# A change to a kernel

A Trainium2 kernel in raw Bass. Each change is traced through the code before it is run; then its result is given, and at the end why.

## The inputs

From the reference program:

~~~python
kernel_name = 'mk_xattn_ffn_d1_seqx_r4_3e3110'
~~~

The reference program's inputs, by name, type and shape:

~~~text
x: float32 [1, 2048, 256]
ctx_1024: float32 [1, 1601, 256]
L0_xattn_Wq: float32 [256, 256]
L0_xattn_bq: float32 [256]
L0_xattn_Wk: float32 [256, 256]
L0_xattn_bk: float32 [256]
L0_xattn_Wv: float32 [256, 256]
L0_xattn_bv: float32 [256]
L0_xattn_Wo: float32 [256, 256]
L0_xattn_bo: float32 [256]
L0_ffn_W_in: float32 [256, 1024]
L0_ffn_b_in: float32 [1024]
L0_ffn_W_out: float32 [1024, 256]
L0_ffn_b_out: float32 [256]
~~~

## The kernel

This version passes the check below. Parts that the changes do not touch are left out, as marked.

~~~python
import concourse.bass as bass
from concourse import mybir
from contextlib import ExitStack
import numpy as np
T = 2048
TC = 1601
D = 256
FF = 1024
NA, NB = 128, 16
NS, NG, NJ = 64, 16, 4
NM = 32
TOPK = int(2 * np.log(T))
AF = TC // NB
NC = 112
def shape_tables():
    a, b = np.arange(NA), np.arange(NB)
    F = np.zeros((NA, NS, 2))
    for s in range(NS):
        F[:, s, 0] = np.cos(2 * np.pi * ((s * a) % NA) / NA)
        F[:, s, 1] = -np.sin(2 * np.pi * ((s * a) % NA) / NA)
    F[:, 0, 1] = 1.0 - 2.0 * (a % 2)
    U = np.zeros((NS, NM, NB, 2))
    V = np.zeros((NS, NM, NB, 2))
    sign = np.ones((NS, NM))
    for s in range(NS):
        for m in range(NM):
            k, part = m // 2, m % 2
            if s:
                f, w = s + NA * k, 2
            elif k == 0:
                f, w, part, src = (T // 2) * part, 1, 0, 0
            elif k < 8:
                f, w, src = NA * k, 2, 0
            else:
                f, w, src = NA // 2 + NA * (k - 8), 2, 1
            th = 2 * np.pi * ((f * b) % T) / T
            c, n = np.cos(th), -np.sin(th)
            if s:
                U[s, m, :, 0], U[s, m, :, 1] = (c, -n) if part == 0 else (n, c)
            else:
                U[s, m, :, src] = c if part == 0 else n
            V[s, m] = U[s, m] * w / T
            if part:
                sign[s, m] = 1.0 if f > T // 2 else -1.0
    P = V * (sign / D)[:, :, None, None]
    UR, UI, W = np.zeros_like(U), np.zeros_like(U), np.zeros_like(V)
    for m in range(NM):
        UR[:, m], UI[:, m] = U[:, m - m % 2], U[:, m - m % 2 + 1]
        W[:, m] = -V[:, m + 1] if m % 2 == 0 else V[:, m - 1]
# ... lines 50 to 55 stand in the diff
        "F": F.reshape(NA, 128),
        "IB": np.tile(np.concatenate([ind[:, 1].ravel(), ind[:, 0].ravel(), ind[0, :, :].ravel()])[None], (128, 1)),
# ... lines 58 to 73 stand in the diff
        at[k] = (pos, pos + x.shape[1])
        pos += x.shape[1]
    return np.concatenate(list(out.values()), 1).astype(np.float32), at
def build(nc, x, ctx_in, wqT, wkT, wvT, wo, winT, wout, cols, rows, tab, out, at):
    f32, bf16, f16 = mybir.dt.float32, mybir.dt.bfloat16, mybir.dt.float16
    ALU, ACT, AX = mybir.AluOpType, mybir.ActivationFunctionType, mybir.AxisListType
    MAGIC = 12582912.0
    TAKEN = -3.3e38
    NCONST = tab.shape[1]
    es = ExitStack()
    with es:
# ... lines 85 to 90 left out
        xh = slot(2)
        xt = slot(3)
        BU = slot(4, 2048).rearrange("p (g c) -> p g c", g=NG)
        NM_ = slot(4, 2048, 2048).rearrange("p (g c) -> p g c", g=NG)
        BUT = slot(6, 2048).rearrange("p (g c) -> p g c", g=NG)
        MIX = slot(6, 2048, 2048).rearrange("p (g c) -> p g c", g=NG)
        ct = slot(5)
        steps = slot(4, 2048, 2048)
        yn = slot(6)
        qt = slot(7)
# ... lines 101 to 107 left out
        def sb(name, shape, dt=f32):
            return es.enter_context(nc.sbuf_tensor(name, shape, dt))
        tabs = sb("tabs", [128, NCONST])
        def tb(name, p=128):
            return tabs[0:p, at[name][0]:at[name][1]]
        def tb3(name):
            return tb(name).rearrange("p (g c) -> p g c", g=NG)
        wqT_s, wkT_s, wvT_s, wo_s = (slot(6, 512, 512 * i).rearrange("p (h n) -> p h n", h=2) for i in range(4))
        wqk, wvo = sb("wqk", [128, 2, D]), sb("wvo", [128, 2, D])
        dcr = sb("dcr", [128, 2, 32])
        qrow = sb("qrow", [1, 32])
        bvo = sb("bvo", [128, D])
        bvb = slot(6, 256, 2304).rearrange("p (h n) -> p h n", h=2)
        winq = sb("winq", [128, 2, FF], bf16)
        woutq = sb("woutq", [128, 8, D], f16)
        colv = sb("colv", [128, 16])
        rowv = sb("rowv", [128, D])
        scr = sb("scr", [128, 4, 1024])
        scr16 = scr[:].rearrange("p n c -> p (n c)").bitcast(mybir.dt.int16)\
                      .rearrange("p (n c two) -> p n c two", n=4, two=2)[:, :, :, 0]
        winq_t = wraw[:, 0:1024].bitcast(bf16).rearrange("p (f d) -> p f d", f=8)
        wtmp = scr[:, 3, 0:2 * D].rearrange("p (n c) -> p n c", n=2)
# ... lines 130 to 138 stand in the diff
            return sm[0:p, sq[0] - n:sq[0]]
        eps, one, posM, negM, mhalf, ve = *(small(1) for _ in range(5)), small(4)
        wqb = small(2)
        st = small(96).rearrange("p (b k) -> p b k", b=NB)
# ... lines 143 to 149 stand in the diff
        cand = scr[0:NB, 2, 0:256]
        left = scr[0:NB, 2, 256:256 + 128]
        left2 = scr[:, 2, 512:512 + 256]
        r1, r2 = small(16), small(16)
        wx, wm, wom = small(8), small(8), small(8)
        rf, hrf, wg, rwg = small(8), small(8), small(1), small(1)
        ss1, ss2 = small(8), small(8)
        ym, hm, am, yb, hb = small(4), small(17), small(1), small(1), small(1)
        ysc, hsc, sc1, sc2 = small(1), small(1), small(8), small(1)
        a1, a2, a3 = small(1, 1), small(1, 1), small(1, 1)
        ones = sb("ones", [128, 128])
        inv = sb("inv", [1, 128])
        identb = sb("identb", [128, 128], bf16)
        ps = es.enter_context(nc.psum_tensor("ps", [128, 8, 512], f32))
        def sem(name):
            return es.enter_context(nc.semaphore(name))
        names = ("ld_F ld_ib ld_wqk ld_tab ld_wv ld_win ld_wout ld_col ld_row "
                 "pe dve_link act_link pool_const bu_ready z_a z_d bt_zero x2b_ready nz_ready "
                 "xh_a xh_d steps_1 steps_ready dc_zero qt_ready wqk_ready wqb_ready dc_ready wvo_ready bvo_ready bvb_ready gram_a gram_d ab_ready own_ready "
                 "ss1_ready ss2_ready wt_ready woutq_ready mean_ready cand_ready v16_ready ex_ready eq_ready wn_ready "
                 "w1_ready vh_ready mix_ready bt_ready w2_ready nm_ready os_a os_d tr_a x2_ready sd_ready "
# ... lines 171 to 173 left out
        S = {n: sem(n) for n in names}
        ld_ctx = [sem(f"ld_ctx{i}") for i in range(4)]
        ld_half = [sem(f"ld_half{i}") for i in range(2)]
        ld_xs = [sem(f"ld_x{i}") for i in range(4)]
# ... lines 178 to 186 stand in the diff
            order += [("IV", i), ("TR", i + 2)]
        order += [("IV", 6), ("IV", 7), ("WB", 0), ("WB", 1)]
        for i in range(0, 8, 2):
            order += [("TY", i), ("TY", i + 1), ("HT", 1 + i // 2)]
        order += [("AM1", 0), ("AM2", 0), ("HT", 5)]
        order += [("M1", i) for i in range(8)] + [("WG1", 0)] + [("M1", i) for i in range(8, 16)] + [("WG2", 0)]
        order += [("M1", i) for i in range(16, 32)] + [("HT", 6), ("HM1", 0), ("HM2", 0), ("HT", 7)]
        order += [("M2", i) for i in range(8)]
        nth = {u: n for n, u in enumerate(order)}
        emptied = {
            "HT": lambda i: [],
            "CD": lambda i: [(S["ct_ready"], i + 1)],
            "GG": lambda i: [(S["wqk_ready"], 1)],
            "SM": lambda i: [(S["dc_ready"], 1)],
            "XD": lambda i: [(S["xt_a" if i % 2 == 0 else "xt_d"], i // 2 + 1)],
            "QP": lambda i: [(S["qt_ready"], i + 1)],
# ... lines 203 to 209 stand in the diff
            "MX": lambda i: [(S["mix_ready"], i + 1)],
            "WG1": lambda i: [(S["wg_ready"], 1)],
            "WG2": lambda i: [(S["rf_ready"], 1)],
            "WB": lambda i: [(S["winq_ready"], i + 1)],
            "TM": lambda i: [(S["cand_ready"], 1)],
            "BC": lambda i: [(S["v16_ready"], 1)],
            "EQ": lambda i: [(S["wn_ready"], 1)],
            "W1": lambda i: [(S["w1_ready"], 1)],
            "W2": lambda i: [(S["w2_ready"], 2)],
# ... lines 219 to 239 left out
        def bank(stage, i):
            return ps[:, nth[stage, i] % 8, :]
        def filled(eng, stage, i):
            eng.wait_ge(S["pe"], nth[stage, i] + 1)
        def take_bank(pe, stage, i):
            n = nth[stage, i]
            if n >= 8:
                prev, k = order[n - 8]
                for s, v in emptied[prev](k):
                    pe.wait_ge(s, v)
            return bank(stage, i)
        block = es.enter_context(nc.Block())
        @block.sync
        def _(sp):
            c3 = ctx_in.rearrange("(a b) d -> a (b d)", b=NB)
            sp.dma_start(tb("F"), tab[:, at["F"][0]:at["F"][1]]).then_inc(S["ld_F"], 16)
# ... lines 256 to 261 left out
            sp.dma_start(tb("IB"), tab[:, at["IB"][0]:at["IB"][1]]).then_inc(S["ld_ib"], 16)
# ... lines 263 to 265 left out
            sp.dma_start(wvT_s, wvT.rearrange("(h p) n -> p h n", p=128)).then_inc(S["ld_wv"], 16)
            sp.dma_start(wo_s, wo.rearrange("(h p) n -> p h n", p=128)).then_inc(S["ld_wv"], 16)
            sp.dma_start(tabs[:, at["UT"][0]:NCONST], tab[:, at["UT"][0]:NCONST]).then_inc(S["ld_tab"], 16)
            sp.dma_start(rowv[:], rows[0:1, :].to_broadcast([128, D])).then_inc(S["ld_row"], 16)
# ... lines 270 to 287 left out
        def _(pool):
# ... lines 289 to 294 left out
            g.memset(ones[:], 1.0).then_inc(S["ones_ready"], 1)
# ... lines 296 to 303 left out
            g.memset(qrow[:], 0.0).then_inc(S["dc_zero"], 1)
            g.memset(BU, 0.0).then_inc(S["pool_const"], 1)
            pool.wait_ge(S["ld_ib"], 16)
            s4 = steps.rearrange("p (s b r) -> p b s r", b=NB, r=2)
            g.tensor_copy(s4[:, 1:NB], tb("IB")[:, 0:128].rearrange("p (s r) -> p s r", r=2).unsqueeze(1).to_broadcast([128, NB - 1, NS, 2]))\
             .then_inc(S["steps_1"], 1)
            g.tensor_copy(s4[:, 0], tb("IB")[:, 128:256].rearrange("p (s r) -> p s r", r=2)).then_inc(S["steps_ready"], 1)
            pool.wait_ge(S["ld_tab"], 16)
            g.tensor_copy(identb[:], tb("I")).then_inc(S["identb_ready"], 1)
# ... lines 313 to 319 left out
            for k in range(3):
# ... lines 321 to 329 left out
                g.tensor_scalar(nmr[:, q], nmr[:, q], -1.0, None, ALU.mult).then_inc(S["rs2_ready"], 1)
                pool.wait_ge(S["rs2_ready"], k + 1)
                b = 4 * k + 3
                g.tensor_scalar(yn[:, 256 * b:256 * b + 256], xs[:, 256 * b:256 * b + 256], rs[:, b:b + 1], nmr[:, b:b + 1],
                                ALU.mult, ALU.add).then_inc(S["y_p"], 1)
            pool.wait_ge(S["ld_row"], 16)
            pool.wait_ge(S["yq_ready"], 4)
            g.tensor_tensor(x3, x3, rowv[:].unsqueeze(1).to_broadcast([128, NB, D]), ALU.add).then_inc(S["x2b_ready"], 1)
            pool.wait_ge(S["hsc_ready"], 1)
            for n in POOL_ROUNDS:
                pool.wait_ge(S["hq_ready"], n - 3)
                g.tensor_scalar(scr[:, n % 4, :], piece(H, n), hsc, MAGIC, ALU.mult, ALU.add).then_inc(S["hu_p"], 1)
# ... lines 342 to 349 left out
        def _(act):
            a = nc.scalar
            linked = [0]
            def link(ins_):
                linked[0] += 1
                ins_.then_inc(S["act_link"], 1)
                act.wait_ge(S["act_link"], linked[0])
# ... lines 357 to 359 left out
            for i in range(8):
                filled(act, "CD", i)
                a.copy(spread(ct, i % 2, i // 2), bank("CD", i).rearrange("p (b s r) -> p b s r", b=4, r=2)).then_inc(S["ct_ready"], 1)
            x3 = xs.rearrange("p (b d) -> p b d", b=NB)
            xh3 = xh.rearrange("p (b d) -> p b d", b=NB)
            y3 = yn.rearrange("p (b d) -> p b d", b=NB)
            filled(act, "GG", 0)
            a.copy(wqk[:].rearrange("p h n -> p (h n)"), bank("GG", 0)).then_inc(S["wqk_ready"], 1)
            filled(act, "SM", 0)
            sm_ = bank("SM", 0)
            a.copy(wqb, sm_[:, 0:2]).then_inc(S["wqb_ready"], 1)
            act.wait_ge(S["dc_zero"], 1)
            for k in range(2):
                a.mul(dcr[:, k, 0:32:2], sm_[:, 2 + k:3 + k].to_broadcast([128, NB]), float(NA))
            a.mul(qrow[0:1, 0:32:2], sm_[0:1, 4:5].to_broadcast([1, NB]), float(NA)).then_inc(S["dc_ready"], 1)
# ... lines 375 to 384 left out
            act.wait_ge(S["ld_tab"], 16)
            for j in range(NJ):
                q = slice(32 * j, 32 * j + 32)
                a.copy(BU[q, :, q], tb3("UT")[q]).then_inc(S["bu_ready"], 1)
            for i in range(0, 8, 2):
                filled(act, "XD", i)
                a.copy(spread(xt, 0, i // 2), bank("XD", i).rearrange("p (b s r) -> p b s r", b=4, r=2)).then_inc(S["xt_a"], 1)
            win3 = wraw[:, 0:2048].rearrange("p (f d) -> p f d", f=8)
            wou3 = wraw[:, 2048:4096].rearrange("p (f d) -> p f d", f=8)
            def quantise(w3, scales, to, f):
                for k in range(2):
                    ins_ = a.activation(wtmp[:, k], w3[:, f + k, :], ACT.Identity, bias=posM, scale=scales[:, f + k:f + k + 1])
                link(ins_)
                for k in range(2):
                    ins_ = a.activation(to[:, f + k, :], wtmp[:, k], ACT.Identity, bias=negM)
                link(ins_)
                return ins_
            filled(act, "WVO", 0)
            a.copy(wvo[:].rearrange("p h n -> p (h n)"), bank("WVO", 0)).then_inc(S["wvo_ready"], 1)
            filled(act, "BVO", 0)
            a.copy(bvo[:], bank("BVO", 0)[:, 0:D]).then_inc(S["bvo_ready"], 1)
            filled(act, "GR", 0)
            a.copy(gram[:, 0:8, :], bank("GR", 0)[:, 0:256].rearrange("p (g c) -> p g c", g=8)).then_inc(S["gram_a"], 1)
            act.wait_ge(S["ss1_ready"], 1)
            for f in range(0, 8, 2):
                quantise(win3, ss1, winq_t, f)
            a.copy(warm[:, 1:2], one).then_inc(S["wt_ready"], 1)
            act.wait_ge(S["bt_zero"], 1)
            for j in range(NJ):
# ... lines 414 to 425 stand in the diff
                for i in units:
                    filled(act, "MX", i)
                    a.copy(MIX[:, 4 * i:4 * i + 4, :].rearrange("p g c -> p (g c)"), bank("MX", i)).then_inc(S["mix_ready"], 1)
            def place(h):
                act.wait_ge(S["nm_c"], h + 1)
                gs = slice(8 * h, 8 * h + 8)
                for j in (0, 1):
                    q = slice(32 * j, 32 * j + 32)
                    ins_ = a.copy(NM_[q, gs, q], pr1[q, gs])
# ... lines 435 to 438 left out
            for i in range(0, 8, 2):
                if i == 4:
                    mixed(2, 3)
                filled(act, "OO", i)
                ins_ = a.copy(spectrum(0, i // 2), bank("OO", i).rearrange("p (s b r) -> p b s r", b=NB, r=2))
# ... lines 444 to 449 left out
            def transposed(k):
                for i in (2 * k, 2 * k + 1):
                    filled(act, "TY", i)
                    a.copy(qt.rearrange("p (h t) -> p h t", h=2)[:, :, 256 * i:256 * i + 256],
                           bank("TY", i).rearrange("p (h t) -> p h t", h=2)).then_inc(S["yt_ready"], 1)
# ... lines 455 to 459 left out
            def turned(i):
                filled(act, "TR", i)
                a.copy(ct[:, 512 * i:512 * i + 512], bank("TR", i)).then_inc(S["tr_a"], 1)
# ... lines 463 to 468 left out
            for i in range(2):
                filled(act, "WB", i)
                a.copy(winq[:, i, :], bank("WB", i).bitcast(bf16)).then_inc(S["winq_ready"], 1)
# ... lines 472 to 482 left out
            yt3 = qt.rearrange("p (h t) -> p h t", h=2)
# ... lines 484 to 489 left out
            for n in range(32):
                c, f = n // 8, n % 8
                filled(act, "M1", n)
                a.activation(H[:, f, 512 * c:512 * c + 512], bank("M1", n), ACT.Gelu,
                             bias=colv[:, 6 + f:7 + f], scale=sc1[:, f:f + 1]).then_inc(S["h_ready"], 1)
            act.wait_ge(S["hsc_ready"], 1)
            def rounded(n):
                if n >= 4:
                    act.wait_ge(S["hq_ready"], n - 3)
                a.activation(scr[:, n % 4, :], piece(H, n),
# ... lines 500 to 511 left out
        def _(dve):
            v = nc.vector
            linked = [0]
            def link(ins_):
                linked[0] += 1
                ins_.then_inc(S["dve_link"], 1)
# ... lines 518 to 536 stand in the diff
                for b in range(8 * k + 6, 8 * k + 8):
                    ins_ = v.tensor_scalar(xh3[:, b, :], x3[:, b, :], mv[:, b, 0:1], rs[:, b:b + 1], ALU.subtract, ALU.mult)
                ins_.then_inc(S["xh_d"], 1)
            dve.wait_ge(S["ld_col"], 16)
            v.tensor_copy(bvb, colv[:, 4:6].unsqueeze(2).to_broadcast([128, 2, 128])).then_inc(S["bvb_ready"], 1)
# ... lines 542 to 550 left out
            def projected(i):
                h, c = i // 4, i % 4
                filled(dve, "QP", i)
                v.scalar_tensor_tensor(out=qt[:, h * 2048 + c * 512:h * 2048 + c * 512 + 512], in0=steps[:, 512 * c:512 * c + 512],
                                       scalar=wqb[:, h:h + 1], in1=bank("QP", i), op0=ALU.mult, op1=ALU.add).then_inc(S["qt_ready"], 1)
# ... lines 556 to 574 left out
            link(v.tensor_reduce(wx, win3, AX.X, ALU.max, apply_absolute_value=True))
            link(v.tensor_scalar(wx, wx, 1e-8, None, ALU.max))
            link(v.reciprocal(ss1, wx))
            v.tensor_scalar(ss1, ss1, 127.0, None, ALU.mult).then_inc(S["ss1_ready"], 1)
            for k in range(1, 8, 2):
# ... lines 580 to 590 stand in the diff
            link(v.tensor_scalar(wom, wom, 1e-8, None, ALU.max))
# ... lines 592 to 607 stand in the diff
            tm = bank("TM", 0)[0:NB, 0:128]
            link(v.max(m16[:, 0:8], tm))
            link(v.match_replace(left, m16[:, 0:8], tm, TAKEN))
# ... lines 611 to 617 stand in the diff
            link(v.match_replace(left2, v16[:, 0:8], bc, TAKEN))
            v.max(v16[:, 8:16], left2).then_inc(S["v16_ready"], 1)
            dve.wait_ge(S["v16_ready"], 1)
            last_v = v16[:, TOPK - 1:TOPK]
            link(v.tensor_scalar(eq, mean, last_v, None, ALU.is_equal))
# ... lines 623 to 639 stand in the diff
                gs = slice(8 * h, 8 * h + 8)
                v.tensor_tensor(pr1[:, gs], w2[:, gs], tb3("UR")[:, gs], ALU.mult)
                v.tensor_tensor(pr2[:, gs], w2[:, gs], tb3("UI")[:, gs], ALU.mult).then_inc(S["w2_ready"], 1)
                dve.wait_ge(S["w2_ready"], h + 1)
                v.tensor_reduce(r1[:, gs], pr1[:, gs], AX.X, ALU.add)
                link(v.tensor_reduce(r2[:, gs], pr2[:, gs], AX.X, ALU.add))
                v.tensor_tensor(pr1[:, gs], tb3("V")[:, gs], r1[:, gs].unsqueeze(2).to_broadcast([128, 8, 32]), ALU.mult)
                link(v.tensor_tensor(pr2[:, gs], tb3("W")[:, gs], r2[:, gs].unsqueeze(2).to_broadcast([128, 8, 32]), ALU.mult))
                v.tensor_tensor(pr1[:, gs], pr1[:, gs], pr2[:, gs], ALU.add).then_inc(S["nm_c"], 1)
                dve.wait_ge(S["nm_c"], h + 1)
                for j in (2, 3):
# ... lines 651 to 659 stand in the diff
                if i == 1:
                    ins_.then_inc(S["z_d"], 1)
                    dve.wait_ge(S["z_d"], 1)
                    ins_ = v.tensor_scalar(constant_bin(1), constant_bin(1), colv[:, 15:16], None, ALU.add)
                ins_.then_inc(S["os_d"], 1)
            y3 = yn.rearrange("p (b d) -> p b d", b=NB)
            def statistics(k):
                for i in (2 * k, 2 * k + 1):
                    filled(dve, "IV", i)
                    v.tensor_tensor(xs[:, 512 * i:512 * i + 512], bank("IV", i), xs[:, 512 * i:512 * i + 512], ALU.add)\
# ... lines 670 to 682 left out
            def normalise(k):
                for b in range(4 * k + ACT_SHARE[k], 4 * k + 4):
                    ins_ = v.tensor_scalar(y3[:, b, :], x3[:, b, :], mv[:, b, 0:1], rs[:, b:b + 1], ALU.subtract, ALU.mult)
                ins_.then_inc(S["y_d"], 1)
            def largest(k):
# ... lines 688 to 692 left out
                return v.tensor_reduce(ym[:, k:k + 1], y3[:, 4 * k:4 * k + 4, :].rearrange("p b d -> p (b d)"), AX.X,
# ... lines 694 to 704 left out
            v.reduce_max(am, ym, AX.X).then_inc(S["am_ready"], 1)
            filled(dve, "AM1", 0)
            v.reduce_max(a2, bank("AM1", 0)[0:1, 0:128], AX.X).then_inc(S["a1_ready"], 1)
            filled(dve, "AM2", 0)
            link(v.tensor_scalar(yb, bank("AM2", 0)[:, 0:1], 1e-8 / 32767.0, None, ALU.max))
# ... lines 710 to 713 left out
            def y_round(c):
                v.tensor_scalar(scr[:, c, :].rearrange("p (h t) -> p h t", h=2), yt3[:, :, 512 * c:512 * c + 512],
                                ysc, MAGIC, ALU.mult, ALU.add).then_inc(S["yu_ready"], 1)
# ... lines 717 to 724 left out
            v.tensor_scalar(sc1, wx, yb, None, ALU.mult).then_inc(S["ysc_ready"], 1)
# ... lines 726 to 729 left out
            for n in range(16):
                c, f = n // 4, 2 * (n % 4)
                if n == 4:
                    filled(dve, "WG1", 0)
                    v.reduce_max(a1, bank("WG1", 0)[0:1, 0:128], AX.X).then_inc(S["wg_ready"], 1)
                if n == 8:
# ... lines 736 to 738 left out
                    v.tensor_scalar(rf, wom, rwg, None, ALU.mult).then_inc(S["rf_ready"], 1)
# ... lines 740 to 744 left out
            v.reduce_max(am, hm, AX.X).then_inc(S["hm_ready"], 1)
            filled(dve, "HM1", 0)
            v.reduce_max(a3, bank("HM1", 0)[0:1, 0:128], AX.X).then_inc(S["ha_ready"], 1)
# ... lines 748 to 750 left out
            v.tensor_scalar(hrf, rf, hsc, None, ALU.mult).then_inc(S["hsc_ready"], 1)
            def rounded(n):
                if n >= 4:
                    dve.wait_ge(S["hq_ready"], n - 3)
                v.tensor_scalar(scr[:, n % 4, :], piece(H, n), hsc, MAGIC, ALU.mult, ALU.add).then_inc(S["hu_d"], 1)
            def low(n):
# ... lines 757 to 760 left out
                v.scalar_tensor_tensor(out=part, in0=scr16[:, n % 4, :], scalar=rf[:, f:f + 1], in1=piece(Hhi, n),
                                       op0=ALU.mult, op1=ALU.subtract).then_inc(S["hq_ready"], 1)
# ... lines 763 to 780 left out
        def _(pe):
            t = nc.tensor
            F = tb("F")
            def done(ins_):
                ins_.then_inc(S["pe"], 1)
            def keep_clock(i, n):
                o = take_bank(pe, "HT", i)
                for _ in range(n):
                    last = t.matmul(o[:, 0:256], ones[:].bitcast(bf16)[:, 0:128], ones[:].bitcast(bf16), start=True, stop=True)
                done(last)
# ... lines 791 to 793 left out
            for i in range(8):
# ... lines 795 to 797 left out
                o = take_bank(pe, "CD", i)
                for k in range(4):
# ... lines 800 to 802 left out
                    last = t.matmul(o[:, 128 * k:128 * k + 128], cx[0:NC, 256 * b + 128 * h:256 * b + 128 * h + 128],
                                    F[0:NC, :], start=True, stop=True)
                done(last)
            pe.wait_ge(S["ld_wqk"], 32)
            o = take_bank(pe, "GG", 0)
            for h in range(2):
                for k in range(2):
                    last = t.matmul(o[:, 256 * h:256 * h + 256], wkT_s[:, k, 128 * h:128 * h + 128], wqT_s[:, k, :],
                                    start=(k == 0), stop=(k == 1))
            done(last)
            pe.wait_ge(S["ld_col"], 16)
            o = take_bank(pe, "SM", 0)
# ... lines 815 to 818 left out
            for h in range(2):
                for k in range(2):
                    t.matmul(o[:, 2 + h:3 + h], wkT_s[:, k, 128 * h:128 * h + 128], colv[:, 2 + k:3 + k],
                             start=(k == 0), stop=(k == 1))
# ... lines 823 to 836 stand in the diff
                h, c = i // 4, i % 4
                o = take_bank(pe, "QP", i)
                for k in range(2):
                    last = t.matmul(o, wqk[:, k, 128 * h:128 * h + 128], ct[:, 2048 * k + 512 * c:2048 * k + 512 * c + 512],
                                    start=(k == 0), stop=(k == 1))
                done(last)
            for i in range(8):
# ... lines 844 to 848 left out
                o = take_bank(pe, "XD", i)
                for k in range(4):
                    b = 4 * bq + k
                    last = t.matmul(o[:, 128 * k:128 * k + 128], xh[:, 256 * b + 128 * h:256 * b + 128 * h + 128],
                                    F, start=True, stop=True)
# ... lines 854 to 931 stand in the diff
                    pe.wait_ge(S["nm_a"], i // 2 + 1)
                    o = take_bank(pe, "MX", i)
                    for m in range(4):
                        g = 4 * i + m
                        last = t.matmul(o[:, 128 * m:128 * m + 128], BUT[:, g, :], NM_[:, g, :], start=True, stop=True)
                    done(last)
# ... lines 938 to 944 stand in the diff
                        g = 4 * q + m
                        last = t.matmul(o[:, 128 * m:128 * m + 128], xh[:, 256 * g + 128 * h:256 * g + 128 * h + 128], MIX[:, g, :],
                                        start=True, stop=True)
                    done(last)
            def turn(i):
                o = take_bank(pe, "TR", i)
                for m in range(2):
                    for h in range(2):
                        c0 = 2048 * h + 128 * (2 * i + m)
                        last = t.transpose(o[:, 256 * m + 128 * h:256 * m + 128 * h + 128], cx[:, c0:c0 + 128], tb("I"))
                done(last)
            def inverse(i):
                pe.wait_ge(S["tr_a"], i + 1)
                done(t.matmul(take_bank(pe, "IV", i), tb("FT"), ct[:, 512 * i:512 * i + 512], start=True, stop=True))
# ... lines 959 to 966 stand in the diff
            pe.wait_ge(S["os_a"], 4)
            pe.wait_ge(S["os_d"], 4)
            turn(0)
            turn(1)
# ... lines 971 to 977 left out
            for h in range(2):
                o = take_bank(pe, "WB", h).bitcast(bf16)
                for f in range(8):
                    last = t.transpose(o[:, 128 * f:128 * f + 128], winq_t[:, f, 128 * h:128 * h + 128], identb[:])
                done(last)
            for i in range(8):
# ... lines 984 to 988 left out
                o = take_bank(pe, "TY", i)
                for h in range(2):
                    for m in range(2):
                        b = 2 * i + m
                        last = t.transpose(o[:, 256 * h + 128 * m:256 * h + 128 * m + 128],
                                           yn[:, 256 * b + 128 * h:256 * b + 128 * h + 128], tb("I"))
                done(last)
# ... lines 996 to 998 left out
            o = take_bank(pe, "AM1", 0)
            done(t.transpose(o[0:1, 0:128], am, tb("I")))
            pe.wait_ge(S["a1_ready"], 1)
            o = take_bank(pe, "AM2", 0)
            done(t.matmul(o[:, 0:1], inv[:], a2, start=True, stop=True))
            keep_clock(5, 8)
            pe.wait_ge(S["winq_ready"], 2)
            def hidden_units(n, count, c, f):
                o = [take_bank(pe, "M1", n + k) for k in range(count)]
                for h in range(2):
                    pe.wait_ge(S["yhi_ready"], h + 1 if c == 0 else c + 2)
                    for k in range(count):
                        fs = slice(128 * (f + k), 128 * (f + k) + 128)
                        t.matmul(o[k], winq[:, h, fs], yhi[:, h, 512 * c:512 * c + 512], start=(h == 0), stop=False)
                pe.wait_ge(S["yq_ready"], c + 1)
                for k in range(count):
                    for h in range(2):
                        fs = slice(128 * (f + k), 128 * (f + k) + 128)
                        last = t.matmul(o[k], winq[:, h, fs], ylo[:, h, 512 * c:512 * c + 512], start=False, stop=(h == 1))
# ... lines 1018 to 1042 left out
            for c in range(2):
# ... lines 1044 to 1064 left out
                for k in range(8):
                    product(o, k, Hhi[:, 7], c, 7)
                    last = product(o, k, Hlo8[:, 3], c, 7, stop=(k % 2 == 1))
# ... lines 1068 to 1075 left out
    tab, at = shape_tables()
# ... lines 1077 to 1093 left out
~~~

## The check

Each version is built for the chip and then run in the instruction-level simulator with its race detector on. The run must end, and the outputs must be finite and agree with the reference within bounds. A version can fail by a data race, a semaphore race, a deadlock, NaN or inf, wrong values, a read of memory that it has not written, or a refusal by the build. The simulator fills memory that was never written with NaN and refuses most reads of bytes that still belong to an earlier tile. The race detector takes semaphore waits and drains, with what follows from them, as order. Queue order serves between TensorE's matmuls and transposes, except in the row-tile case below; on another engine it does not order a compute instruction's write after an earlier compute instruction's read, whatever the distance. It also counts as data races, when nothing orders them, two engines on one PSUM bank and 32-partition quadrant, reads included; two matmuls from different row tiles of one tiling mode into one bank and quadrant; and two Pool instructions in which different Q7 cores both read or both write the same 16 partitions, the cores being counted from each operand's start partition. A wait on an engine's compute instruction covers its earlier compute instructions. Most reads of SBUF or PSUM bytes last written under another tensor's name are refused, padding included.

## Change 1, to the kernel above

~~~diff
--- before.py
+++ after.py
@@ -50,6 +50,10 @@
     UR[0, 1], UI[0, 0:2], W[0, 0:2] = U[0, 1], 0, 0
     rows = [AF + 1 if x < TC - AF * NB else AF for x in range(NB)]
     ind = np.stack([F[0:rows[x]].sum(0) for x in range(NB)], 1)
+    def quartered(x):
+        y = np.zeros((4, 32) + x.shape[1:])
+        y[:, 0:NG] = x.reshape((4, 4, NJ) + x.shape[1:]).swapaxes(1, 2).reshape((4, NG) + x.shape[1:])
+        return y.reshape((128,) + x.shape[1:])
     def by_row(x):
         return x.reshape(NG, NJ, NM, 32).transpose(1, 2, 0, 3).reshape(128, -1)
     out = {
@@ -58,16 +62,16 @@
         "UT": U.reshape(NG, NJ, NM, 32).transpose(1, 3, 0, 2).reshape(128, -1),
         "IND": ind.reshape(NG, 128).T,
         "U": by_row(U), "P": by_row(P),
-        "FR": np.concatenate([F.reshape(NA, NG, NJ, 2).transpose(2, 1, 3, 0).reshape(NS, 256), np.zeros((64, 256))], 0),
-        "J": np.kron(np.eye(NJ), np.ones((NM, NG))),
-        "JT": np.concatenate([np.kron(np.eye(NJ), np.ones((NG, NM))), np.zeros((64, 128))], 0),
-        "G": np.concatenate([np.tile(np.eye(NG), (NJ, 1)), np.zeros((64, NG))], 0),
+        "FR": quartered(F.transpose(1, 2, 0).reshape(NS, 256)),
+        "J": np.concatenate([np.kron(np.eye(NJ), np.ones((NM, 4))), np.zeros((128, NG))], 1),
+        "JT": quartered(np.kron(np.ones((NG, 1)), np.kron(np.eye(NJ), np.ones((1, NM))))),
+        "G": quartered(np.kron(np.tile(np.eye(4), (4, 1)), np.ones((NJ, 1)))),
         "UR": by_row(UR), "UI": by_row(UI), "V": by_row(V), "W": by_row(W),
         "FT": F.transpose(1, 2, 0).reshape(128, NA),
         "I": np.eye(128),
         "L": np.triu(np.ones((128, 128)), 1),
         "DK": np.concatenate([np.kron(np.eye(NB), np.ones((1, NB))), np.zeros((112, 256))], 0),
-        "FS": F.reshape(NA, NG, NJ, 2).transpose(0, 3, 2, 1).reshape(NA, 128),
+        "FS": quartered(F.transpose(1, 2, 0)).transpose(2, 1, 0).reshape(NA, 256),
     }
     at, pos = {}, 0
     for k, x in out.items():
@@ -130,9 +134,9 @@
         gram = scr[:, 0, 0:512].rearrange("p (g c) -> p g c", g=NG)
         pr1 = scr[:, 0, 512:1024].rearrange("p (g c) -> p g c", g=NG)
         pr2 = scr[:, 1, 0:512].rearrange("p (g c) -> p g c", g=NG)
-        own = scr[0:NS, 1, 512:1024]
-        ins = sb("ins", [NS, NM])
-        sm = sb("sm", [128, 705])
+        own = scr[:, 1, 512:512 + 128]
+        ins = sb("ins", [128, NM])
+        sm = sb("sm", [128, 721])
         sq = [0]
         def small(n, p=128):
             sq[0] += n
@@ -143,7 +147,7 @@
         mv = small(32).rearrange("p (b k) -> p b k", b=NB)
         sd, rs, nt, nmr = small(16), small(16), small(16), small(16)
         warm = small(2)
-        ab, mean, ex, wn, eq, pre, gone = (small(16) for _ in range(7))
+        ab, mean, ex, wn, eq, pre, gone, above = (small(16) for _ in range(8))
         negmx, zr, rz, eqrow, neq = (small(1) for _ in range(5))
         m16 = small(16, NB)
         v16, exv, eqv = small(16), small(16), small(16)
@@ -178,9 +182,10 @@
         order = []
         order += [("HT", 0)] + [("CD", i) for i in range(8)] + [("GG", 0), ("SM", 0)]
         order += [("QP", i) for i in range(8)] + [("XD", i) for i in range(8)]
-        order += [("WVO", 0), ("BVO", 0), ("GR", 0), ("GR", 1), ("VP", 0), ("UU", 0), ("VP", 1), ("IN", 0)]
-        order += [("ME", 0), ("TM", 0), ("VP", 2), ("BC", 0), ("VP", 3), ("EQ", 0), ("W1", 0), ("W2", 0)]
-        order += [("VP", 4), ("VP", 5), ("MX", 0), ("MX", 1), ("VP", 6), ("VP", 7)]
+        order += [("WVO", 0), ("BVO", 0), ("VP", 0), ("GR", 0), ("VP", 1), ("VP", 2), ("GR", 1), ("UU", 0), ("VP", 3), ("UU", 1)]
+        order += [("VP", 4), ("IN", 0), ("VP", 5), ("ME", 0), ("TM", 0), ("VP", 6), ("VP", 7), ("BC", 0), ("VP", 8), ("VP", 9)]
+        order += [("EQ", 0), ("VP", 10), ("W1", 0), ("W2", 0)] + [("VP", i) for i in range(11, 15)]
+        order += [("MX", 0), ("MX", 1), ("VP", 15)]
         order += [("OO", i) for i in range(4)] + [("MX", 2), ("MX", 3)]
         order += [("OO", i) for i in range(4, 8)] + [("TR", 0), ("TR", 1)]
         for i in range(6):
@@ -203,7 +208,7 @@
             "GR": lambda i: [(S["gram_d" if i else "gram_a"], 1)],
             "WVO": lambda i: [(S["wvo_ready"], 1)],
             "BVO": lambda i: [(S["bvo_ready"], 1)],
-            "UU": lambda i: [(S["ab_ready"], 1)],
+            "UU": lambda i: [(S["ab_ready"], i + 1)],
             "VP": lambda i: [(S["vh_ready"], i + 1)],
             "IN": lambda i: [(S["own_ready"], 1)],
             "ME": lambda i: [(S["mean_ready"], 1)],
@@ -414,12 +419,14 @@
                 q = slice(32 * j, 32 * j + 32)
                 a.copy(BUT[q, :, q], tb3("U")[q]).then_inc(S["bt_ready"], 1)
             a.activation(warm[:, 0:1], one, ACT.Exp)
+            act.wait_ge(S["ss2_ready"], 1)
+            for f in range(0, 4, 2):
+                quantise(wou3, ss2, woutq, f)
             act.wait_ge(S["v16_ready"], 1)
             link(a.mul(negmx, v16[:, 0:1], -1.0))
             a.activation(exv[:, 0:TOPK], v16[:, 0:TOPK], ACT.Exp, bias=negmx, accum_out=zr)
             a.activation(ex, mean, ACT.Exp, bias=negmx).then_inc(S["ex_ready"], 1)
-            act.wait_ge(S["ss2_ready"], 1)
-            for f in range(0, 8, 2):
+            for f in range(4, 8, 2):
                 quantise(wou3, ss2, woutq, f)
             a.copy(warm[:, 1:2], one).then_inc(S["woutq_ready"], 1)
             def mixed(*units):
@@ -518,19 +525,15 @@
                 dve.wait_ge(S["dve_link"], linked[0])
             x3 = xs.rearrange("p (b d) -> p b d", b=NB)
             xh3 = xh.rearrange("p (b d) -> p b d", b=NB)
-            def vproj(i):
-                filled(dve, "VP", i)
-                for k in range(2):
-                    gg = 2 * i + k
-                    ins_ = v.scalar_tensor_tensor(out=xh[:, 256 * gg:256 * gg + 256], in0=bvo[:],
-                                                  scalar=tb("IND")[:, gg:gg + 1],
-                                                  in1=bank("VP", i)[:, 256 * k:256 * k + 256],
-                                                  op0=ALU.mult, op1=ALU.add)
-                ins_.then_inc(S["vh_ready"], 1)
+            def vproj(*units):
+                for i in units:
+                    filled(dve, "VP", i)
+                    v.scalar_tensor_tensor(out=xh[:, 256 * i:256 * i + 256], in0=bvo[:], scalar=tb("IND")[:, i:i + 1],
+                                           in1=bank("VP", i)[:, 0:256], op0=ALU.mult, op1=ALU.add).then_inc(S["vh_ready"], 1)
             def spread_bins(dst, src):
-                return v.tensor_tensor(dst.rearrange("s (g b r) -> s g b r", g=NG, r=2),
-                                       src[0:NS, 0:NM].rearrange("s (r b) -> s b r", r=2).unsqueeze(1).to_broadcast([NS, NG, NB, 2]),
-                                       tb("G", NS).unsqueeze(2).unsqueeze(3).to_broadcast([NS, NG, NB, 2]), ALU.mult)
+                return v.tensor_tensor(dst.rearrange("s (g b r) -> s g b r", g=4, r=2),
+                                       src[:, 0:NM].rearrange("s (r b) -> s b r", r=2).unsqueeze(1).to_broadcast([128, 4, NB, 2]),
+                                       tb("G").unsqueeze(2).unsqueeze(3).to_broadcast([128, 4, NB, 2]), ALU.mult)
             def normalise_x(k):
                 dve.wait_ge(S["sd_ready"], k + 1)
                 reciprocal_root(v, 8 * k, 8 * k + 8, link, v.reciprocal(rs[:, 8 * k:8 * k + 8], sd[:, 8 * k:8 * k + 8])).then_inc(S["rs_ready"], 1)
@@ -580,11 +583,6 @@
                 filled(dve, "XD", k)
                 v.tensor_copy(spread(xt, 1, k // 2), bank("XD", k).rearrange("p (b s r) -> p b s r", b=4, r=2))\
                  .then_inc(S["xt_d"], 1)
-            dve.wait_ge(S["ld_tab"], 16)
-            dve.wait_ge(S["bvo_ready"], 1)
-            filled(dve, "GR", 1)
-            v.tensor_copy(gram[:, 8:16, :], bank("GR", 1)[:, 0:256].rearrange("p (g c) -> p g c", g=8)).then_inc(S["gram_d"], 1)
-            vproj(0)
             dve.wait_ge(S["ld_wout"], 16)
             wou3 = wraw[:, 2048:4096].rearrange("p (f d) -> p f d", f=8)
             link(v.tensor_reduce(wom, wou3, AX.X, ALU.max, apply_absolute_value=True))
@@ -592,16 +590,24 @@
             v.tensor_reduce(wg, wom, AX.X, ALU.max).then_inc(S["wom_ready"], 1)
             link(v.reciprocal(ss2, wom))
             v.tensor_scalar(ss2, ss2, 127.0, None, ALU.mult).then_inc(S["ss2_ready"], 1)
-            filled(dve, "UU", 0)
-            link(v.tensor_tensor(pr1, bank("UU", 0).rearrange("p (g c) -> p g c", g=NG), tb3("U"), ALU.mult))
-            link(v.tensor_reduce(ab, pr1, AX.X, ALU.add))
-            v.tensor_tensor(pr2, tb3("P"), ab.unsqueeze(2).to_broadcast([128, NG, 32]), ALU.mult)\
-             .then_inc(S["ab_ready"], 1)
-            vproj(1)
+            dve.wait_ge(S["ld_tab"], 16)
+            dve.wait_ge(S["bvo_ready"], 1)
+            vproj(0, 1, 2)
+            filled(dve, "GR", 1)
+            v.tensor_copy(gram[:, 8:16, :], bank("GR", 1)[:, 0:256].rearrange("p (g c) -> p g c", g=8)).then_inc(S["gram_d"], 1)
+            for h in range(2):
+                gs = slice(8 * h, 8 * h + 8)
+                filled(dve, "UU", h)
+                link(v.tensor_tensor(pr1[:, gs], bank("UU", h)[:, 0:256].rearrange("p (g c) -> p g c", g=8), tb3("U")[:, gs], ALU.mult))
+                link(v.tensor_reduce(ab[:, gs], pr1[:, gs], AX.X, ALU.add))
+                v.tensor_tensor(pr2[:, gs], tb3("P")[:, gs], ab[:, gs].unsqueeze(2).to_broadcast([128, 8, 32]), ALU.mult)\
+                 .then_inc(S["ab_ready"], 1)
+                vproj(3 + h)
             filled(dve, "IN", 0)
-            link(v.tensor_tensor(own.rearrange("s (g c) -> s g c", g=NG), bank("IN", 0)[0:NS, :].rearrange("s (g c) -> s g c", g=NG),
-                                 tb("G", NS).unsqueeze(2).to_broadcast([NS, NG, NM]), ALU.mult))
-            v.tensor_reduce(ins[:], own.rearrange("s (g c) -> s c g", g=NG), AX.X, ALU.add).then_inc(S["own_ready"], 1)
+            link(v.tensor_tensor(own.rearrange("s (g c) -> s g c", g=4), bank("IN", 0)[:, 0:128].rearrange("s (g c) -> s g c", g=4),
+                                 tb("G").unsqueeze(2).to_broadcast([128, 4, NM]), ALU.mult))
+            v.tensor_reduce(ins[:], own.rearrange("s (g c) -> s c g", g=4), AX.X, ALU.add).then_inc(S["own_ready"], 1)
+            vproj(5)
             filled(dve, "ME", 0)
             v.tensor_copy(mean, bank("ME", 0)[:, 0:NB]).then_inc(S["mean_ready"], 1)
             filled(dve, "TM", 0)
@@ -611,7 +617,7 @@
             link(v.max(m16[:, 8:16], left))
             v.tensor_tensor(cand.rearrange("p (k i) -> p k i", k=NB), m16.unsqueeze(1).to_broadcast([NB, NB, NB]),
                             tb("DK", NB).rearrange("p (k i) -> p k i", k=NB), ALU.mult).then_inc(S["cand_ready"], 1)
-            vproj(2)
+            vproj(6, 7)
             filled(dve, "BC", 0)
             bc = bank("BC", 0)[:, 0:256]
             link(v.max(v16[:, 0:8], bc))
@@ -623,17 +629,19 @@
             v.reduce_sum(eqrow, eq, AX.X).then_inc(S["eq_ready"], 1)
             link(v.tensor_scalar(eqv[:, 0:TOPK], v16[:, 0:TOPK], last_v, None, ALU.is_equal))
             link(v.reduce_sum(neq, eqv[:, 0:TOPK], AX.X))
+            link(v.tensor_scalar(above, mean, last_v, None, ALU.is_gt))
             dve.wait_ge(S["ex_ready"], 1)
             link(v.reciprocal(rz, zr))
+            link(v.tensor_scalar(ex, ex, rz, None, ALU.mult))
             filled(dve, "EQ", 0)
             link(v.tensor_tensor_scan(pre, ones[:, 0:NB], eq, bank("EQ", 0)[:, 0:1], ALU.mult, ALU.add))
             link(v.scalar_tensor_tensor(out=gone, in0=pre, scalar=neq, in1=eq, op0=ALU.is_le, op1=ALU.mult))
-            link(v.scalar_tensor_tensor(out=gone, in0=mean, scalar=last_v, in1=gone, op0=ALU.is_gt, op1=ALU.add))
-            v.scalar_tensor_tensor(out=wn, in0=gone, scalar=rz, in1=ex, op0=ALU.mult, op1=ALU.mult)\
-             .then_inc(S["wn_ready"], 1)
+            link(v.tensor_tensor(gone, gone, above, ALU.add))
+            v.tensor_tensor(wn, gone, ex, ALU.mult).then_inc(S["wn_ready"], 1)
+            vproj(8)
             filled(dve, "W1", 0)
             spread_bins(own, bank("W1", 0)).then_inc(S["w1_ready"], 1)
-            vproj(3)
+            vproj(9, 10)
             filled(dve, "W2", 0)
             w2 = bank("W2", 0).rearrange("p (g c) -> p g c", g=NG)
             for h in range(2):
@@ -651,9 +659,8 @@
                     q = slice(32 * j, 32 * j + 32)
                     ins_ = v.tensor_copy(NM_[q, gs, q], pr1[q, gs])
                 ins_.then_inc(S["nm_ready"], 1)
-                vproj(4 + h)
-            vproj(6)
-            vproj(7)
+                vproj(11 + 2 * h, 12 + 2 * h)
+            vproj(15)
             for i in range(1, 8, 2):
                 filled(dve, "OO", i)
                 ins_ = v.tensor_copy(spectrum(1, i // 2), bank("OO", i).rearrange("p (s b r) -> p b s r", b=NB, r=2))
@@ -823,14 +830,14 @@
             for k in range(2):
                 last = t.matmul(o[0:1, 4:5], colv[:, k:k + 1], colv[:, 2 + k:3 + k], start=(k == 0), stop=(k == 1))
             done(last)
-            def vproj(i):
-                o = take_bank(pe, "VP", i)
-                for m in range(2):
-                    for k in range(2):
-                        c0 = 2048 * k + 128 * (2 * i + m)
-                        last = t.matmul(o[:, 256 * m:256 * m + 256], ct[:, c0:c0 + 128], wvo[:, k, :],
-                                        start=(k == 0), stop=(k == 1))
-                done(last)
+            def value_product(o, i, k):
+                c0 = 2048 * k + 128 * i
+                return t.matmul(o[:, 0:256], ct[:, c0:c0 + 128], wvo[:, k, :], start=(k == 0), stop=(k == 1))
+            def vproj(*units):
+                for i in units:
+                    o = take_bank(pe, "VP", i)
+                    value_product(o, i, 0)
+                    done(value_product(o, i, 1))
             pe.wait_ge(S["wqk_ready"], 1)
             pe.wait_ge(S["ct_ready"], 8)
             for i in range(8):
@@ -854,78 +861,112 @@
                 done(last)
             def quadrants():
                 return [(j, slice(32 * j, 32 * j + 32)) for j in range(NJ)]
-            def gramian(i):
-                o = take_bank(pe, "GR", i)
-                for m in range(8):
-                    for k in range(2):
-                        for j, q in quadrants():
-                            c0 = 2048 * k + 128 * (8 * i + m) + 32 * j
-                            last = t.matmul(o[q, 32 * m:32 * m + 32], qt[:, c0:c0 + 32], xt[:, c0:c0 + 32],
-                                            start=(k == 0), stop=(k == 1))
-                            if c0 == 0:
-                                t.matmul(o[q, 0:32], ct[:, 0:32], dcr[:, 0, :], start=False, stop=False)
-                                t.matmul(o[q, 0:32], ct[:, 2048:2080], dcr[:, 1, :], start=False, stop=False)
-                                t.matmul(o[q, 0:32], tb("IB", 1)[:, 256:288], qrow[:], start=False, stop=False)
-                done(last)
+            def gramian(o, g):
+                m = g % 8
+                for k in range(2):
+                    for j, q in quadrants():
+                        c0 = 2048 * k + 128 * g + 32 * j
+                        last = t.matmul(o[q, 32 * m:32 * m + 32], qt[:, c0:c0 + 32], xt[:, c0:c0 + 32],
+                                        start=(k == 0), stop=(k == 1))
+                        if c0 == 0:
+                            t.matmul(o[q, 0:32], ct[:, 0:32], dcr[:, 0, :], start=False, stop=False)
+                            t.matmul(o[q, 0:32], ct[:, 2048:2080], dcr[:, 1, :], start=False, stop=False)
+                            t.matmul(o[q, 0:32], tb("IB", 1)[:, 256:288], qrow[:], start=False, stop=False)
+                return last
+            def weight_product(o, h, k):
+                return t.matmul(o[:, 256 * h:256 * h + 256], wvT_s[:, k, 128 * h:128 * h + 128], wo_s[:, k, :],
+                                start=(k == 0), stop=(k == 1))
+            def both_ways(o, g):
+                return t.matmul(o[:, 32 * (g % 8):32 * (g % 8) + 32], BU[:, g, :], gram[:, g, :], start=True, stop=True)
             pe.wait_ge(S["ld_wv"], 32)
-            o = take_bank(pe, "WVO", 0)
-            for h in range(2):
-                for k in range(2):
-                    last = t.matmul(o[:, 256 * h:256 * h + 256], wvT_s[:, k, 128 * h:128 * h + 128], wo_s[:, k, :],
-                                    start=(k == 0), stop=(k == 1))
-            done(last)
-            pe.wait_ge(S["bvb_ready"], 1)
-            o = take_bank(pe, "BVO", 0)
-            for k in range(2):
-                last = t.matmul(o[:, 0:D], bvb[:, k, :], wo_s[:, k, :], start=(k == 0), stop=(k == 1))
-            done(last)
+            ow = take_bank(pe, "WVO", 0)
+            weight_product(ow, 0, 0)
+            weight_product(ow, 0, 1)
             pe.wait_ge(S["qt_ready"], 8)
             pe.wait_ge(S["xt_a"], 4)
             pe.wait_ge(S["xt_d"], 4)
             pe.wait_ge(S["dc_ready"], 1)
-            gramian(0)
-            gramian(1)
+            og = take_bank(pe, "GR", 0)
+            gramian(og, 0)
+            weight_product(ow, 1, 0)
+            gramian(og, 1)
+            done(weight_product(ow, 1, 1))
+            gramian(og, 2)
+            pe.wait_ge(S["bvb_ready"], 1)
+            ob = take_bank(pe, "BVO", 0)
+            t.matmul(ob[:, 0:D], bvb[:, 0, :], wo_s[:, 0, :], start=True, stop=False)
+            gramian(og, 3)
+            done(t.matmul(ob[:, 0:D], bvb[:, 1, :], wo_s[:, 1, :], start=False, stop=True))
+            gramian(og, 4)
             pe.wait_ge(S["wvo_ready"], 1)
-            vproj(0)
+            o = take_bank(pe, "VP", 0)
+            value_product(o, 0, 0)
+            gramian(og, 5)
+            done(value_product(o, 0, 1))
+            gramian(og, 6)
+            o = take_bank(pe, "VP", 1)
+            value_product(o, 1, 0)
+            done(gramian(og, 7))
+            done(value_product(o, 1, 1))
+            og = take_bank(pe, "GR", 1)
+            gramian(og, 8)
+            o = take_bank(pe, "VP", 2)
+            value_product(o, 2, 0)
+            gramian(og, 9)
+            done(value_product(o, 2, 1))
+            gramian(og, 10)
             pe.wait_ge(S["bu_ready"], NJ)
-            o = take_bank(pe, "UU", 0)
             pe.wait_ge(S["gram_a"], 1)
-            for g in range(NG):
-                if g == 8:
-                    pe.wait_ge(S["gram_d"], 1)
-                last = t.matmul(o[:, 32 * g:32 * g + 32], BU[:, g, :], gram[:, g, :], start=True, stop=True)
+            ou = take_bank(pe, "UU", 0)
+            for g in range(11, 16):
+                both_ways(ou, g - 11)
+                last = gramian(og, g)
             done(last)
-            vproj(1)
-            pe.wait_ge(S["ab_ready"], 1)
+            for g in range(5, 8):
+                last = both_ways(ou, g)
+            done(last)
+            vproj(3)
+            pe.wait_ge(S["gram_d"], 1)
+            ou = take_bank(pe, "UU", 1)
+            for g in range(8, 16):
+                last = both_ways(ou, g)
+            done(last)
+            vproj(4)
+            pe.wait_ge(S["ab_ready"], 2)
             o = take_bank(pe, "IN", 0)
-            done(t.matmul(o[0:NS, :], tb("J"), pr2.rearrange("p g c -> p (g c)"), start=True, stop=True))
+            for n, q in quadrants():
+                last = t.matmul(o[q, 0:128], tb("J"), pr2[:, 4 * n:4 * n + 4, :].rearrange("p g c -> p (g c)"), start=True, stop=True)
+            done(last)
+            vproj(5)
             pe.wait_ge(S["own_ready"], 1)
             o = take_bank(pe, "ME", 0)
             for r in range(2):
-                last = t.matmul(o[:, 0:NB], tb("FR", NS)[:, 128 * r:128 * r + 128], ins[:, r:NM:2],
+                last = t.matmul(o[:, 0:NB], tb("FR")[:, 128 * r:128 * r + 128], ins[:, r:NM:2],
                                 start=(r == 0), stop=(r == 1))
             done(last)
             pe.wait_ge(S["mean_ready"], 1)
             o = take_bank(pe, "TM", 0)
             done(t.transpose(o[0:NB, 0:128], mean, tb("I")))
-            vproj(2)
+            vproj(6, 7)
             pe.wait_ge(S["cand_ready"], 1)
             o = take_bank(pe, "BC", 0)
             done(t.matmul(o[:, 0:256], ones[0:NB, :], cand, start=True, stop=True))
-            vproj(3)
+            vproj(8, 9)
             pe.wait_ge(S["eq_ready"], 1)
             o = take_bank(pe, "EQ", 0)
             done(t.matmul(o[:, 0:1], tb("L"), eqrow, start=True, stop=True))
+            vproj(10)
             pe.wait_ge(S["wn_ready"], 1)
             o = take_bank(pe, "W1", 0)
             for r in range(2):
-                last = t.matmul(o[0:NS, 16 * r:16 * r + 16], tb("FS")[:, NS * r:NS * r + NS], wn, start=True, stop=True)
+                last = t.matmul(o[:, 16 * r:16 * r + 16], tb("FS")[:, 128 * r:128 * r + 128], wn, start=True, stop=True)
             done(last)
             pe.wait_ge(S["w1_ready"], 1)
             o = take_bank(pe, "W2", 0)
-            done(t.matmul(o, tb("JT", NS), own, start=True, stop=True))
-            vproj(4)
-            vproj(5)
+            for n, q in quadrants():
+                last = t.matmul(o[:, 128 * n:128 * n + 128], tb("JT")[q, :], own[q, :], start=True, stop=True)
+            done(last)
+            vproj(11, 12, 13, 14)
             def mix(*units):
                 for i in units:
                     pe.wait_ge(S["nm_ready"], i // 2 + 1)
@@ -938,7 +979,7 @@
             def attend(*units):
                 for i in units:
                     q, h = i // 2, i % 2
-                    pe.wait_ge(S["vh_ready"], 2 * q + 2)
+                    pe.wait_ge(S["vh_ready"], 4 * q + 4)
                     pe.wait_ge(S["mix_ready"], q + 1)
                     o = take_bank(pe, "OO", i)
                     for m in range(4):
@@ -959,8 +1000,7 @@
             pe.wait_ge(S["nz_ready"], 1)
             pe.wait_ge(S["bt_ready"], NJ)
             mix(0, 1)
-            vproj(6)
-            vproj(7)
+            vproj(15)
             attend(0, 1, 2, 3)
             mix(2, 3)
             attend(4, 5, 6, 7)
~~~

### Trace

1. The hunks in order.
- Tables: `quartered` spreads 64 rows over four quadrants, 16 used and 16 zero each. FR, JT, G and FS use it; J becomes [128,32], G [128,4], FS [128,256].
- `own` becomes [128,128], `ins` [128,32]; `sm` grows 705 to 721 for `above`.
- `order`: 16 VP units, 2 UU units, new sequence.
- `emptied["UU"]` waits `ab_ready` i+1.
- ScalarE: `quantise(wou3...)` split around the Exp.
- VectorE: single-unit `vproj`, `spread_bins` with g=4, `wom` block earlier, UU in halves, `above`, `ex` scaled in place, new `vproj` positions.
- TensorE: GR interleaved with WVO, BVO, VP, UU; IN and W2 as four matmuls each; `vh_ready` wait 4q+4.

2. Numbering of `order`. HT0=0, CD=1..8, GG=9, SM=10, QP=11..18, XD=19..26. Then, with bank n%8:
WVO 27(3), BVO 28(4), VP0 29(5), GR0 30(6), VP1 31(7), VP2 32(0), GR1 33(1), UU0 34(2), VP3 35(3), UU1 36(4), VP4 37(5), IN 38(6), VP5 39(7), ME 40(0), TM 41(1), VP6 42(2), VP7 43(3), BC 44(4), VP8 45(5), VP9 46(6), EQ 47(7), VP10 48(0), W1 49(1), W2 50(2), VP11..14 51..54(3..6), MX0 55(7), MX1 56(0), VP15 57(1).

3. Do the `done` calls follow this order? In program order: `weight_product(ow, 1, 1)`, the BVO matmul, `value_product(o, 0, 1)`, `gramian(og, 7)`, `value_product(o, 1, 1)`, `value_product(o, 2, 1)`, then after the `range(11, 16)` loop `last` is the gramian of g=15 (GR1), then `both_ways` g=7 (UU0), VP3, UU1, VP4, IN, VP5, ME, TM, VP6, VP7, BC, VP8, VP9, EQ, VP10, W1, W2, VP11..14, MX0, MX1, VP15. This is 27..57 item for item, so each `filled` value names its own unit.

4. Interleaved accumulation groups. WVO (bank 3), BVO (4), VP0 (5), GR0 (6), VP1 (7) are open together, as are VP2 (0), GR1 (1), UU0 (2): all different banks. The Trainium skill, PSUM — Partial Sum Buffer, states that a first matmul clears written-bits only for its own bank and the quadrants it writes. Within bank 3, h=0 closes with k=1 before h=1 starts. Within GR, for one g each quadrant q has start k=0 then k=1 on the same columns, and the three extra matmuls hit quadrant 0 before its k=1. No group loses its bits.

5. Early `take_bank` waits: a cycle? GR0 (30) waits for XD3, already met by `xt_d` 4. VP0..VP2, GR1, UU0 wait on XD2, XD4, XD5, XD6, XD7, all met. VP3 (35) waits `wvo_ready`. UU1 (36) waits `bvo_ready`. VP4 waits `vh_ready` 1; IN waits `gram_a`; VP5, ME wait `vh_ready` 2, 3; TM `gram_d`; VP6 `ab_ready` 1; VP7 `vh_ready` 4; BC `ab_ready` 2; VP8 `vh_ready` 5; VP9 `own_ready`; EQ `vh_ready` 6; VP10 `mean_ready`; W1 `cand_ready`; W2 `vh_ready` 7; VP11 `vh_ready` 8; VP12 `v16_ready`; VP13 (53) `vh_ready` 9; VP14 `vh_ready` 10; MX0 `wn_ready`; MX1 `vh_ready` 11; VP15 `w1_ready`.
VectorE order: VP0,1,2, GR1, UU0, VP3, UU1, VP4, IN, VP5, ME, TM, VP6,7, BC, EQ, VP8, W1, VP9,10, W2, VP11,12, 13,14, 15. VP8..10 are read late, but their banks are first needed at 53, 54, 56, after W2 is issued; `vproj(9, 10)` precedes the W2 read on VectorE. `vh_ready` increments run 0..15 in order, and `attend` q=3 waits 16. VP0 needs `wvo_ready`, which ScalarE gives after `filled(act, "WVO", 0)` = pe 28, issued earlier. No cycle.

6. ScalarE. The moved `act.wait_ge(S["ss2_ready"], 1)` is met by the `wom` block, which depends only on `ld_wout`. `quantise` links each step, so `wtmp` reuse is ordered; f=0,2 then 4,6 covers all eight. `ex`: written by ScalarE with `ex_ready`, then `link(v.tensor_scalar(ex, ex, rz, ...))` after `dve.wait_ge(S["ex_ready"], 1)`. `above` is written and linked before its read; 705+16=721 fits the added `small(16)`.

7. `xh` overwrite by `vproj(0, 1, 2)`: `filled` pe 30 covers the XD matmuls (up to pe 27) that read `xh`. The UU halves touch disjoint `gs` of `pr1`, `ab`, `pr2`, with links between writer and reader. `both_ways(ou, 0..7)` reads `gram[:, 0:8]` after `gram_a`; g=8..15 after `gram_d`. `own` (scr[:,1,512:640]) is rewritten by `spread_bins` after linked later instructions have covered the `tensor_reduce` that read it.

8. IN. `t.matmul(o[q, 0:128], tb("J"), pr2[:, 4n:4n+4, :])`: stationary [128,32], K=128 from partition 0, output partitions 32n..32n+31. These are column tiles of one row position, with disjoint quadrants; all 128 partitions by 128 columns are written before VectorE reads them after pe 39. Columns 16..31 of J are zero, so the padding rows are zeros. J column c selects j=c//4, while `quartered` places source row (a,b,c) at 32a+4c+b, so j=c and G row b is eye(4)[b]; the layouts agree. ME and W1 use full 128-row tables, FS [128,256] sliced at 128r. Closed.

9. W2. The loop issues, for n=0..3:
`t.matmul(o[:, 128 * n:128 * n + 128], tb("JT")[q, :], own[q, :], start=True, stop=True)`.
- n=0: operands on partitions 0..31, output bank 2, partitions 0..127, columns 0..127.
- n=1: operands on 32..63, bank 2, partitions 0..127, columns 128..255.
- n=3: operands on 96..127, bank 2, columns 384..511.
K=32 and the operands' start partition set the row tile: the Trainium skill, TensorE: Matmul & The Clock Gate, ties the row position to where lhsT and rhs start, allows 0/32/64/96, and says such matmuls run concurrently. So the operands are legal, and these are four row tiles (0,32,64,96) of one 32-row mode. All four write `o`, one bank, on all four quadrants. Is anything between them? Only the last carries `done`; there is no `wait_ge` or drain inside the loop. Disjoint columns do not help: the Trainium skill, PSUM — Partial Sum Buffer, says different row tiles may not access one bank at once and that disjoint addresses in a bank and quadrant still collide. The check excludes queue order across row tiles. The pair n=0, n=1 is an unordered conflict on every schedule.

10. After W2: `vproj(11 + 2 * h, 12 + 2 * h)` gives 11..14 and needs pe 52..55, issued before `mix(0, 1)` waits `nm_ready`. OO0 takes W2's bank after `w2_ready` 2. The entries for OO, TR and IV in `emptied` are left out. The table grows by 128 columns for FS and shrinks 32 for J and 12 for G, a small change.

11. Weighing. Counts, bank hand-overs, accumulation bits and shapes close in steps 3 to 8. A build refusal of a tile position is not shown by the printed lines. The first certain fault is the W2 loop, four row tiles writing bank 2 with no wait. The forecast is a data race reported as a PSUM bank conflict at the second W2 matmul.

Verdict before the run: it fails with a data race (chance of passing: 5 in 100).

### Result

The version failed with a data race.

~~~text
PsumBankConflict: PSUM bank conflict (core 0): PE WRITE(ps) and the earlier PE WRITE(ps) both use PSUM bank 2, partitions 0-31, and nothing orders them: the earlier instruction is PE instruction #299 and engine PE is only synchronized with PE instructions through #298. PSUM collision: two Tensor Engine matmuls from different row tiles (stationary operands at SBUF partitions 0 and 32, tiling mode 32x128) write the same PSUM bank quadrant (partitions 0-127 and 0-127) without ordering. The PE array runs different row tiles of one tiling mode concurrently; on trn2 this is NRT error 1004 (PSUM_COLLISION) at 4 or more fp32 columns per matmul and silently wrong sums at 1-2 columns.
Prior Instruction I-1349 :  PE Matmult wait:S[vh_ready]>=7 out=[dt.float32@ps_set+1024:[[4096, 128], [1, 128]]] in=[dt.float32@scr_set+1536:[[4096, 32], [1, 128]], dt.float32@tabs_set+2256:[[5332, 32], [1, 128]]] start_tensor_calc=True stop_tensor_calc=True tile_size=(32, 128) tile_position=(0, 0) 
Current Instruction I-1350 :  PE Matmult out=[dt.float32@ps_set+1152:[[4096, 128], [1, 128]]] in=[dt.float32@scr_set+132608:[[4096, 32], [1, 128]], dt.float32@tabs_set+172880:[[5332, 32], [1, 128]]] start_tensor_calc=True stop_tensor_calc=True tile_size=(32, 128) tile_position=(32, 0) 
~~~

## Trying a fix

Step 9 found this fault. Prior I-1349, PE #299, is the n=0 matmul (row tile 0); I-1350 is n=1 (row tile 32). Both write bank 2, partitions 0-127, from the 32x128 mode without order. Each matmul after n=0 must wait for its predecessor's completion on a separate count that leaves "pe" unchanged.

~~~diff
--- before.py
+++ after.py
@@ -172,5 +172,5 @@
                  "xh_a xh_d steps_1 steps_ready dc_zero qt_ready wqk_ready wqb_ready dc_ready wvo_ready bvo_ready bvb_ready gram_a gram_d ab_ready own_ready "
                  "ss1_ready ss2_ready wt_ready woutq_ready mean_ready cand_ready v16_ready ex_ready eq_ready wn_ready "
-                 "w1_ready vh_ready mix_ready bt_ready w2_ready nm_ready os_a os_d tr_a x2_ready sd_ready "
+                 "w1_ready vh_ready mix_ready bt_ready w2_ready w2_tile nm_ready os_a os_d tr_a x2_ready sd_ready "
                  "var_ready rs_ready y_a y_d y_p yt_ready am_ready a1_ready ysc_ready winq_ready "
                  "wom_ready wg_ready rf_ready yu_ready yhi_ready yq_ready h_ready hm_ready ha_ready hsc_ready "
@@ -965,5 +965,9 @@
             o = take_bank(pe, "W2", 0)
             for n, q in quadrants():
+                if n > 0:
+                    pe.wait_ge(S["w2_tile"], n)
                 last = t.matmul(o[:, 128 * n:128 * n + 128], tb("JT")[q, :], own[q, :], start=True, stop=True)
+                if n < NJ - 1:
+                    last.then_inc(S["w2_tile"], 1)
             done(last)
             vproj(11, 12, 13, 14)
~~~

The counts 1, 2 and 3 order the four row tiles in turn, and each increment follows from an already issued matmul, so no cycle arises. The fourth alone increments "pe", so unit numbering stays intact. IN uses column tiles and needs no such wait. One more semaphore is the new cost. The remaining risk is a later fault hidden in left-out buffer or bank hand-overs, since the run stopped at W2; the printed layouts and waits agree. Chance of passing: 85 in 100.

The patched version passed the check.

The run confirms that the waits on `w2_tile` order the four row tiles and that no second fault lay behind the first; the patched version was not run on a chip. The patch cures the fault and gives up only the overlap of the four matmuls, which one bank does not allow. The cause's "must wait" is too strong: separate banks would also do, as would matmuls over all 128 partitions, each with a table that is zero outside its own quadrant.

## Why change 1 failed

The rule comes from the message and from the Trainium skill, PSUM — Partial Sum Buffer, which agree: matmuls from different row tiles of one tiling mode that write one bank and quadrant need explicit order, disjoint columns included. Before the change, W2 was a single matmul over 64 partitions, so no second row tile wrote its bank.

A chip would show the fault too: at 128 fp32 columns per matmul, above the threshold of 4, the page gives error 1004 (not run).

The trace in hindsight. Step 9 decided the case, and it holds. The result settles the open doubt in step 11: the build accepted the row-tile positions. The message also shows the W2 wait on `vh_ready` 7 of step 5. Step 10's OO0 hand-over rests on the printed `"W2"` entry of `emptied`; the entries for OO, TR and IV, which later hand-overs use, are left out, and the patched version passed with them. Step 4's "open together" is too wide: WVO is closed before BVO starts, and VP2 before UU0 starts; its conclusion stands, because the groups that do overlap are in different banks. Step 6's clause that the `wom` block depends only on `ld_wout` is too narrow: `ld_wout` is the block's own wait, but VectorE reaches it only after the printed `filled(dve, "XD", k)` waits and after left-out lines.

To carry over: when a matmul is split into pieces of one tiling mode whose stationary and moving operands start at different 32-partition offsets, check whether the outputs share a PSUM bank and quadrant; if so they need a wait or an explicit drain between them, or another layout such as separate banks, even at disjoint columns.
